# Clearing the attention accumulation table in pieces, inside the edge loop rather than before it

A Trainium2 kernel in raw Bass, reviewed for correctness before it was run.

## The reference

~~~python
import numpy as np
import jax
import jax.numpy as jnp
def _softmax(x, axis=-1):
    return jax.nn.softmax(x, axis=axis)
def _gelu(x):
    return jax.nn.gelu(x, approximate=True)
def _silu(x):
    return jax.nn.silu(x)
def _sigmoid(x):
    return jax.nn.sigmoid(x)
def _layernorm(x, axis=-1, eps=1e-05):
    m = jnp.mean(x, axis=axis, keepdims=True)
    v = jnp.var(x, axis=axis, keepdims=True)
    return (x - m) / jnp.sqrt(v + eps)
def _scatter_add(tgt, idx, src, axis=0):
    return tgt.at[idx].add(src)
def _segment_sum(src, seg, n):
    return jax.ops.segment_sum(src, seg, n)
kernel_name = 'mk_gnn_preln_d2_gnn_r32_1933d9'
def setup_inputs(seed: int=0):
    np.random.seed(seed)
    _w = jnp.asarray
    def _rec_inputs():
        import jax
        import jax.numpy as jnp
        _gk = jax.random.key(seed)
        x = -0.000202 + 1 * jax.random.normal(jax.random.fold_in(_gk, 1), (50000, 128), jnp.float32)
        src = jax.random.randint(jax.random.fold_in(_gk, 2), (50000,), 0, 50000, jnp.int32)
        dst = jnp.minimum((50000 * jax.random.uniform(jax.random.fold_in(_gk, 3), (50000,)) ** 2.0).astype(jnp.int32), 49999)
        _o = jnp.argsort(dst, stable=True)
        src = src[_o]
        dst = dst[_o]
        edge_attr_128 = -4.21973e-05 + 0.999841 * jax.random.normal(jax.random.fold_in(_gk, 12), (50000, 128), jnp.float32)
        return (x, src, dst, edge_attr_128)
    x, src, dst, edge_attr_128 = _rec_inputs()
    def _L0_gnn_setup():
        import jax, jax.numpy as jnp
        import numpy as np
        H = 8
        DH = 16
        D = 128
        EPS_BN = 1e-05
        def _batchnorm(h, gamma, beta):
            mu = h.mean(axis=0)
            var = h.var(axis=0)
            return (h - mu) / jnp.sqrt(var + EPS_BN) * gamma + beta
        def _forward(x, edge_attr, edge_index, Wq, Wk, We, Wv, bn1_g, bn1_b, W1, b1, W2, b2, bn2_g, bn2_b):
            N = x.shape[0]
            src, dst = (edge_index[0], edge_index[1])
            Q_h = (x @ Wq).reshape(N, H, DH)
            K_h = (x @ Wk).reshape(N, H, DH)
            V_h = (x @ Wv).reshape(N, H, DH)
            E_e = (edge_attr @ We).reshape(-1, H, DH)
            score = K_h[src] * Q_h[dst] / np.sqrt(DH) * E_e
            score = jnp.exp(jnp.clip(score.sum(-1, keepdims=True), -5.0, 5.0))
            msg = V_h[src] * score
            wV = jax.ops.segment_sum(msg, dst, num_segments=N)
            Z = jax.ops.segment_sum(score, dst, num_segments=N)
            h_attn = (wV / (Z + 1e-06)).reshape(N, D)
            h = x + h_attn
            h = _batchnorm(h, bn1_g, bn1_b)
            h2 = jax.nn.relu(h @ W1 + b1)
            h2 = h2 @ W2 + b2
            h = h + h2
            h = _batchnorm(h, bn2_g, bn2_b)
            return h
        key = jax.random.key(seed)
        ks = jax.random.split(key, 16)
        N, E = (50000, 18750)
        s = 1.0 / np.sqrt(D)
        inp = {'x': jax.random.normal(ks[0], (N, D), jnp.float32), 'edge_attr': jax.random.normal(ks[1], (E, D), jnp.float32), 'edge_index': jax.random.randint(ks[2], (2, E), 0, N, jnp.int64), 'Wq': jax.random.normal(ks[3], (D, D), jnp.float32) * s, 'Wk': jax.random.normal(ks[4], (D, D), jnp.float32) * s, 'We': jax.random.normal(ks[5], (D, D), jnp.float32) * s, 'Wv': jax.random.normal(ks[6], (D, D), jnp.float32) * s, 'bn1_g': jnp.ones((D,), jnp.float32), 'bn1_b': jnp.zeros((D,), jnp.float32), 'W1': jax.random.normal(ks[7], (D, 2 * D), jnp.float32) * s, 'b1': jnp.zeros((2 * D,), jnp.float32), 'W2': jax.random.normal(ks[8], (2 * D, D), jnp.float32) * (1.0 / np.sqrt(2 * D)), 'b2': jnp.zeros((D,), jnp.float32), 'bn2_g': jnp.ones((D,), jnp.float32), 'bn2_b': jnp.zeros((D,), jnp.float32)}
        return inp
    _L0_gnn_all = _L0_gnn_setup()
    _L0_gnn_in = {k: v for k, v in _L0_gnn_all.items() if k in ('Wq', 'Wk', 'We', 'Wv', 'bn1_g', 'bn1_b', 'W1', 'b1', 'W2', 'b2', 'bn2_g', 'bn2_b')}
    del _L0_gnn_all
    def _L1_gnn_setup():
        import jax, jax.numpy as jnp
        import numpy as np
        N_NODES = 3125
        N_EDGES = 50000
        D_IN = 128
        D_OUT = 128
        key = jax.random.key(seed)
        k1, k2, k3, k4, k5 = jax.random.split(key, 5)
        feature = jax.random.normal(k1, (N_NODES, D_IN), dtype=jnp.float32)
        src = jax.random.randint(k2, (N_EDGES,), 0, N_NODES, dtype=jnp.int32)
        dst = jax.random.randint(k3, (N_EDGES,), 0, N_NODES, dtype=jnp.int32)
        bound = float(np.sqrt(6.0 / (D_IN + D_OUT)))
        W_self = jax.random.uniform(k4, (D_IN, D_OUT), jnp.float32, -bound, bound)
        W_inter = jax.random.uniform(k5, (D_IN, D_OUT), jnp.float32, -bound, bound)
        return {'feature': feature, 'src': src, 'dst': dst, 'W_self': W_self, 'W_inter': W_inter}
    _L1_gnn_all = _L1_gnn_setup()
    _L1_gnn_in = {k: v for k, v in _L1_gnn_all.items() if k in ('W_self', 'W_inter')}
    del _L1_gnn_all
    return {'x': x, 'src': src, 'dst': dst, 'edge_attr_128': edge_attr_128, 'L0_gnn_Wq': _L0_gnn_in['Wq'], 'L0_gnn_Wk': _L0_gnn_in['Wk'], 'L0_gnn_We': _L0_gnn_in['We'], 'L0_gnn_Wv': _L0_gnn_in['Wv'], 'L0_gnn_bn1_g': _L0_gnn_in['bn1_g'], 'L0_gnn_bn1_b': _L0_gnn_in['bn1_b'], 'L0_gnn_W1': _L0_gnn_in['W1'], 'L0_gnn_b1': _L0_gnn_in['b1'], 'L0_gnn_W2': _L0_gnn_in['W2'], 'L0_gnn_b2': _L0_gnn_in['b2'], 'L0_gnn_bn2_g': _L0_gnn_in['bn2_g'], 'L0_gnn_bn2_b': _L0_gnn_in['bn2_b'], 'L1_gnn_W_self': _L1_gnn_in['W_self'], 'L1_gnn_W_inter': _L1_gnn_in['W_inter']}
def reference(x, src, dst, edge_attr_128, L0_gnn_Wq, L0_gnn_Wk, L0_gnn_We, L0_gnn_Wv, L0_gnn_bn1_g, L0_gnn_bn1_b, L0_gnn_W1, L0_gnn_b1, L0_gnn_W2, L0_gnn_b2, L0_gnn_bn2_g, L0_gnn_bn2_b, L1_gnn_W_self, L1_gnn_W_inter):
    import jax
    import jax.numpy as jnp
    def _L0_gnn_ref(x, edge_attr, edge_index, Wq, Wk, We, Wv, bn1_g, bn1_b, W1, b1, W2, b2, bn2_g, bn2_b):
        import jax, jax.numpy as jnp
        import numpy as np
        H = 8
        DH = 16
        D = 128
        EPS_BN = 1e-05
        def _batchnorm(h, gamma, beta):
            mu = h.mean(axis=0)
            var = h.var(axis=0)
            return (h - mu) / jnp.sqrt(var + EPS_BN) * gamma + beta
        def _forward(x, edge_attr, edge_index, Wq, Wk, We, Wv, bn1_g, bn1_b, W1, b1, W2, b2, bn2_g, bn2_b):
            N = x.shape[0]
            src, dst = (edge_index[0], edge_index[1])
            Q_h = (x @ Wq).reshape(N, H, DH)
            K_h = (x @ Wk).reshape(N, H, DH)
            V_h = (x @ Wv).reshape(N, H, DH)
            E_e = (edge_attr @ We).reshape(-1, H, DH)
            score = K_h[src] * Q_h[dst] / np.sqrt(DH) * E_e
            score = jnp.exp(jnp.clip(score.sum(-1, keepdims=True), -5.0, 5.0))
            msg = V_h[src] * score
            wV = jax.ops.segment_sum(msg, dst, num_segments=N)
            Z = jax.ops.segment_sum(score, dst, num_segments=N)
            h_attn = (wV / (Z + 1e-06)).reshape(N, D)
            h = x + h_attn
            h = _batchnorm(h, bn1_g, bn1_b)
            h2 = jax.nn.relu(h @ W1 + b1)
            h2 = h2 @ W2 + b2
            h = h + h2
            h = _batchnorm(h, bn2_g, bn2_b)
            return h
        return _forward(x, edge_attr, edge_index, Wq, Wk, We, Wv, bn1_g, bn1_b, W1, b1, W2, b2, bn2_g, bn2_b)
    def _L1_gnn_ref(feature, src, dst, W_self, W_inter):
        import jax, jax.numpy as jnp
        import numpy as np
        N_NODES = 3125
        N_EDGES = 50000
        D_IN = 128
        D_OUT = 128
        n = feature.shape[0]
        ones = jnp.ones_like(src, dtype=jnp.float32)
        out_deg = jnp.clip(jax.ops.segment_sum(ones, src, num_segments=n), 1.0)
        in_deg = jnp.clip(jax.ops.segment_sum(ones, dst, num_segments=n), 1.0)
        h = feature * (out_deg ** (-0.5))[:, None]
        h_self = jax.ops.segment_sum(h[src], dst, num_segments=n)
        m_inter = h[src] * feature[dst]
        h_inter = jax.ops.segment_sum(m_inter, dst, num_segments=n)
        rst = h_self @ W_self + h_inter @ W_inter
        rst = rst * (in_deg ** (-0.5))[:, None]
        rst = rst + feature @ W_self
        return rst
    edge_index = jnp.stack([src, dst])
    h = jnp.maximum(_layernorm(x, axis=-1), 0.0)
    x = x + _L0_gnn_ref(h, edge_attr_128, edge_index, L0_gnn_Wq, L0_gnn_Wk, L0_gnn_We, L0_gnn_Wv, L0_gnn_bn1_g, L0_gnn_bn1_b, L0_gnn_W1, L0_gnn_b1, L0_gnn_W2, L0_gnn_b2, L0_gnn_bn2_g, L0_gnn_bn2_b)
    h = jnp.maximum(_layernorm(x, axis=-1), 0.0)
    x = x + _L1_gnn_ref(h, src, dst, L1_gnn_W_self, L1_gnn_W_inter)
    return x
_drawn_inputs = setup_inputs
def setup_inputs(seed=0):
    import zlib
    import numpy as np
    out = dict(_drawn_inputs(seed))
    spreads = {'L0_gnn_bn1_g': (1.0, 0.2),
     'L0_gnn_bn1_b': (0.0, 0.384),
     'L0_gnn_b1': (0.0, 0.348),
     'L0_gnn_b2': (0.0, 0.8),
     'L0_gnn_bn2_g': (1.0, 0.2),
     'L0_gnn_bn2_b': (0.0, 0.1)}
    factors = {}
    for name, (base, spread) in spreads.items():
        noise = np.random.default_rng([zlib.crc32(name.encode()), seed]).standard_normal(out[name].shape)
        drawn = base * np.exp(spread * noise) if base else spread * noise
        out[name] = jnp.asarray(drawn.astype(out[name].dtype))
    for name, factor in factors.items():
        out[name] = (out[name] * factor).astype(out[name].dtype)
    return out
~~~

## The kernel before

This version passed the check below.

Parts that the change does not touch are left out, as marked.

~~~python
import concourse.bass as bass
from concourse import mybir
from contextlib import ExitStack
FP32 = mybir.dt.float32
FP16 = mybir.dt.float16
I32 = mybir.dt.int32
ALU = mybir.AluOpType
ACT = mybir.ActivationFunctionType
AX = mybir.AxisListType
P = 128
N = 50000
D = 128
H, DH = 8, 16
EPS = 1e-5
ET = N // P
ER = N - ET * P
EU = ET // 2
NG = 97
NT = 4 * NG
NR, NRC = 112, 3
assert P * NT + NR * NRC == N and EU * 2 == ET
NC = NT + NRC
RING = 6
KEPT = 7 * RING
HI = ET + 2
ROW = 144
WCOL, CCOL = D, D + H
USED = D + H + 1
TROWS = N + P
class Step:
    def __init__(self, eng, index, turn, slot, bank, tail, sizes, ring=1, kept=False):
        self.eng, self.index, self.turn, self.slot, self.tail = eng, index, turn, slot, tail
        self.rows, self.tiles = sizes[1] if tail else sizes[0]
        self.width = self.rows * self.tiles
        self.bank = bank
        self.first = isinstance(index, int) and index == 0
        self.done = self.value(index + 1)
        self.kept = kept
        self.had_moved = not kept and (not isinstance(index, int) or index >= KEPT + ring)
        self.moved_turn = turn - KEPT // ring
    def value(self, x):
        return x if isinstance(x, int) else self.eng.snap(x)
    def had(self, n):
        return not isinstance(self.index, int) or self.index >= n
    def ago(self, n):
        return self.value(self.index + (1 - n)) if self.had(n) else None
    def landed(self, n=1):
        return self.value(self.turn * (16 * n) + 16 * n)
    def landed_before(self, n=1):
        return self.value(self.turn * (16 * n))
    def moved(self, n=1):
        return self.value(self.moved_turn * (16 * n) + 16 * n)
    def moved_before(self, n=1):
        return self.value(self.moved_turn * (16 * n))
def walk(eng, units, ring, stages, sizes, keep=0):
    most = max(lag for lag, _ in stages)
    lap = ring if ring % 2 == 0 else 2 * ring
    def full(u):
        for lag, fn in stages:
            at = u - lag
            if 0 <= at <= units:
                fn(Step(eng, at, at // ring, at % ring, at % 2, at == units, sizes, ring, at < keep))
    def loop(first, turns, kept):
        with eng.Fori(0, turns) as i:
            for part in range(lap):
                for lag, fn in stages:
                    at = first + part - lag
                    fn(Step(eng, i * lap + at, i * (lap // ring) + at // ring, at % ring, at % 2, False,
                            sizes, ring, kept))
    start = 0
    if keep:
# ... lines 72 to 76 left out
        start += turns * lap
    first = keep + most + ring
    first += (units - first) % lap
    for u in range(start, first):
        full(u)
    loop(first, (units - first) // lap, False)
    for u in range(units, units + most + 1):
        full(u)
EDGE_SIZES = ((P, 2), (ER, 1))
NODE_SIZES = ((P, 4), (NR, NRC))
# ... lines 87 to 98 left out
def group_rows(t, s):
    return t[s.index, :, 0:s.width] if s.tail else t[bass.ds(s.index, 1), :, :].rearrange("a p n -> p (a n)")
def stat_cols(t, s):
    return t[:, s.index, :] if s.tail else t[:, bass.ds(s.index, 1), :].rearrange("p a b -> p (a b)")
def wait_stored(eng, sems, first=0):
    for i, s in enumerate(sems):
        eng.wait_ge(s, 16 * len(range(first + i, NG + 1, len(sems))))
def resident_cols(k, s):
    if isinstance(s.index, int):
        return k["resident"][:, s.index, :]
    return k["resident"][:, bass.ds(s.index, 1), :].rearrange("p a n -> p (a n)")
def resident_rows(k, s):
    return resident_cols(k, s).rearrange("p (t f) -> p t f", t=4)
def stage_semaphore(nc, ctx, name):
    sem = nc.alloc_semaphore(name)
    ctx.sems.append(sem)
    return sem
class Stage(ExitStack):
# ... lines 117 to 123 left out
def spread(ap, n):
    a, b = ap.shape
    return ap.unsqueeze(2).broadcast_to([a, b, n])
def build(nc, x, src, dst, edge_attr, Wq, Wk, We, Wv, bn1_g, bn1_b, W1, b1, W2, b2, bn2_g, bn2_b,
          W_self, W_inter, out):
    ctx = ExitStack()
    with ctx:
        def sb(name, shape, dt=FP32):
            return ctx.enter_context(nc.sbuf_tensor(name, shape, dt))
        def dram(name, shape):
            return nc.dram_tensor(name, shape, FP32, kind="Internal").ap()
        k = {}
        k["bank"] = [ctx.enter_context(nc.psum_tensor(f"bank{i}", [P, 512], FP32)) for i in range(8)]
        k["table"] = dram("table", (TROWS, ROW))
        k["sums"] = [dram(f"sums{i}", (TROWS, D)) for i in range(2)]
        k["h1T"] = dram("h1T", (NG + 1, P, 512))
        k["zT"] = dram("zT", (NG + 1, P, 512))
# ... lines 141 to 171 left out
def edge_stages(nc, k, x, src, dst, edge_attr, Wq, Wk, We, Wv, bn1_g, bn1_b, W1, b1, W2, b2, bn2_g,
                bn2_b, W_self, W_inter):
    ctx = Stage(nc)
    with ctx:
        def sb(name, shape, dt=FP32):
            return ctx.enter_context(nc.sbuf_tensor(name, shape, dt))
        def sem(name):
            return stage_semaphore(nc, ctx, name)
        table, ident, dst_f, ends, target = k["table"], k["ident"], k["dst_f"], k["ends"], k["target"]
        src_i = sb("src_i", [P, ET + 1], I32)
        dst_i = sb("dst_i", [P, ET + 1], I32)
# ... lines 183 to 191 left out
        ones = sb("ones", [P, P])
        zero_cols = 2169
        zeros = sb("zeros", [P, zero_cols])
        index = sb("index", [P, 2, 2, 2], I32)
        rows_in = sb("rows_in", [P, 2, 2, 2, D])
# ... lines 197 to 213 left out
        wr = sb("wr", [P, 2, H])
        message = sb("message", [P, 2, 2, ROW])
        same = sb("same", [P, 2, 2, P])
        earlier = sb("earlier", [P, 2, P])
# ... lines 218 to 220 left out
        hot_hi = sb("hot_hi", [P, 2, 2, HI], FP16)
        group = sb("group", [P, 2, 2, ROW])
        add_at = sb("add_at", [P, 2, 2], I32)
        hist = sb("hist", [P, HI])
        histT = sb("histT", [P, 4, P])
        loaded, cleared, const_ready = sem("loaded"), sem("cleared"), sem("const_ready")
        prep, zeros_ready = sem("prep"), sem("zeros_ready")
        index_ready = sem("index_ready")
        landed = [sem(f"landed{i}") for i in range(2)]
        attr_landed = [sem(f"attr_landed{i}") for i in range(2)]
        stats_ready, mv_ready, negmean_ready = sem("stats_ready"), sem("mv_ready"), sem("negmean_ready")
        ln_ready, rstd_ready, h_ready = sem("ln_ready"), sem("rstd_ready"), sem("h_ready")
        turned, attr_turned, dst_turned = sem("turned"), sem("attr_turned"), sem("dst_turned")
        hT_ready, attrT_ready = sem("hT_ready"), sem("attrT_ready")
        same_ready, rank_ready = sem("same_ready"), sem("rank_ready")
        move_ready, target_ready = sem("move_ready"), sem("target_ready")
        hot_ready, counted = sem("hot_ready"), sem("counted")
        products_ready, q_ready = sem("products_ready"), sem("q_ready")
        kq_ready, kqe_ready, raw_ready = sem("kq_ready"), sem("kqe_ready"), sem("raw_ready")
        rr_ready, scaled_ready, clipped_ready = sem("rr_ready"), sem("scaled_ready"), sem("clipped_ready")
        weight_ready, wr_ready, message_ready = sem("weight_ready"), sem("wr_ready"), sem("message_ready")
        grouped, group_ready = sem("grouped"), sem("group_ready")
        rows_added, held = sem("rows_added"), sem("held")
        sums_cleared, weights_loaded = sem("sums_cleared"), sem("weights_loaded")
        hist_ready, hist_turned, histT_ready, degree_stored = (
            sem("hist_ready"), sem("hist_turned"), sem("histT_ready"), sem("degree_stored"))
        bank = k["bank"]
        bank_rows, bank_turned, bank_hist, bank_group = bank[0:4]
        rowsT = bank_rows[:, :].rearrange("p (a e) -> p a e", a=4)
        attr_ps = bank_turned[:, 0:2 * P].rearrange("p (a e) -> p a e", a=2)
        dst_ps = bank_turned[:, 2 * P:4 * P].rearrange("p (a e) -> p a e", a=2)
        kv = [b[:, :].rearrange("p (t a f) -> p t a f", t=2, a=2) for b in bank[4:6]]
        qe = [b[:, :].rearrange("p (t a f) -> p t a f", t=2, a=2) for b in bank[6:8]]
        grp = bank_group[:, 0:2 * ROW].rearrange("p (t f) -> p t f", t=2)
        hist_ps = bank_hist[:, 0:HI]
        histT_ps = bank_rows[:, :].rearrange("p (a e) -> p a e", a=4)
        weight_loads = [
            (k["Wkv"][:, 0:D], Wk), (k["Wkv"][:, D:2 * D], Wv), (k["Wq"][:, :], Wq), (k["We"][:, :], We),
            (k["W1"][:, :], W1), (k["W2"][:, :, :], W2.rearrange("(c p) n -> p c n", p=P)),
            (k["Ws"][:, :], W_self), (k["Wi"][:, :], W_inter),
        ] + [(k["b1"][:, c:c + 1], b1[c * D:(c + 1) * D].rearrange("(p o) -> p o", o=1)) for c in range(2)
        ] + [(k[name][:, :], v.rearrange("(p o) -> p o", o=1)) for name, v in
             (("b2", b2), ("g1", bn1_g), ("be1", bn1_b), ("g2", bn2_g), ("be2", bn2_b))]
        index_loads = [
            (t[:, 0:ET], v[0:P * ET].rearrange("(p t) -> p t", p=P)) for t, v in ((src_i, src), (dst_i, dst))
        ] + [(t[0:ER, ET:ET + 1], v[P * ET:N].rearrange("(p t) -> p t", t=1))
             for t, v in ((src_i, src), (dst_i, dst))]
        with nc.Block() as block:
            @block.sync
            def _(sp):
                for to, of in index_loads:
                    sp.dma_start(to, of).then_inc(loaded, 16)
                sp.wait_ge(zeros_ready, 1)
                flat = table.rearrange("r f -> (r f)").rearrange("(p c n) -> p c n", p=P, n=zero_cols)
                sp.dma_start(flat, zeros[:, :].unsqueeze(1).broadcast_to([P, TROWS * ROW // P // zero_cols,
                                                                          zero_cols])).then_inc(cleared, 16)
                sp.wait_ge(cleared, 16)
            @block.gpsimd
            def _(pool):
                nc.gpsimd.iota(count_i[:, :], pattern=[[1, HI]], base=0, channel_multiplier=0)\
                    .then_inc(const_ready, 1)
                nc.gpsimd.iota(prow_i[:, :], pattern=[[1, 1]], base=N, channel_multiplier=1)\
                    .then_inc(const_ready, 1)
                pool.wait_ge(prep, 1)
                nc.gpsimd.affine_select(out=ident[:, :], in_=ones[:, :], compare_op=ALU.is_equal, fill=0.0,
                                        base=0, pattern=[[-1, P]], channel_multiplier=1)\
                    .then_inc(const_ready, 1)
                nc.gpsimd.affine_select(out=before[:, :], in_=ones[:, :], compare_op=ALU.is_gt, fill=0.0,
                                        base=0, pattern=[[-1, P]], channel_multiplier=1)\
                    .then_inc(const_ready, 1)
            @block.scalar
            def _(act):
                for to, of in weight_loads:
                    act.dma_start(to, of).then_inc(weights_loaded, 16)
                act.wait_ge(weights_loaded, 16 * len(weight_loads))
            @block.vector
            def _(dve):
                dve.memset(zeros[:, :], 0.0).then_inc(zeros_ready, 1)
                dve.memset(ones[:, :], 1.0).then_inc(prep, 1)
                dve.memset(message[:, :, :, USED:ROW], 0.0).then_inc(prep, 1)
                dve.memset(message[:, :, :, CCOL:CCOL + 1], 1.0).then_inc(prep, 1)
                dve.memset(k["eps"][:, :], EPS).then_inc(prep, 1)
                dve.wait_ge(const_ready, 2)
                dve.tensor_copy(count_h[:, :], count_i[:, :])
                dve.tensor_copy(spare_row[:, :], prow_i[:, :]).then_inc(prep, 1)
                dve.wait_ge(loaded, 16 * len(index_loads))
                for rows, c0, c1 in ((P, 0, ET), (ER, ET, ET + 1)):
                    a = slice(0, rows), slice(c0, c1)
                    dve.tensor_copy(ends[a[0], a[1], 0], src_i[a])
                    dve.tensor_copy(ends[a[0], a[1], 1], dst_i[a])
                    dve.tensor_copy(dst_f[a], dst_i[a])
                    dve.tensor_scalar(bits[a], src_i[a], P - 1, None, ALU.bitwise_and).then_inc(prep, 1)
                dve.wait_ge(prep, 7)
                for rows, c0, c1 in ((P, 0, ET), (ER, ET, ET + 1)):
                    a = slice(0, rows), slice(c0, c1)
                    dve.tensor_copy(src_lo[a], bits[a])
                    dve.tensor_scalar(spare[a], dst_f[a], -1.0, spare_row[0:rows, :], ALU.mult, ALU.add)\
                        .then_inc(prep, 1)
                dve.wait_ge(prep, 9)
                for rows, c0, c1 in ((P, 0, ET), (ER, ET, ET + 1)):
                    a = slice(0, rows), slice(c0, c1)
                    dve.tensor_scalar(bits[a], src_i[a], 7, None, ALU.logical_shift_right).then_inc(prep, 1)
                dve.wait_ge(prep, 11)
                for rows, c0, c1 in ((P, 0, ET), (ER, ET, ET + 1)):
                    a = slice(0, rows), slice(c0, c1)
                    dve.tensor_copy(src_hi[a], bits[a]).then_inc(prep, 1)
        with nc.Block() as block:
            @block.sync
            def _(sp):
                def load_attr(s):
                    free = s.ago(2)
                    if s.had(2):
                        sp.wait_ge(attr_turned, free)
                    sp.dma_start(attr[0:s.rows, s.slot, 0:s.tiles, :], edge_rows(edge_attr, s))\
                        .then_inc(attr_landed[s.slot], 16)
                def clear_sums(s):
                    rows, parts = (TROWS - 2 * P * EU, (TROWS - 2 * P * EU) // 2) if s.tail else (2 * P, P)
                    r0 = s.value(s.index * (2 * P))
                    for t in k["sums"]:
                        part = t[r0:r0 + rows, :] if s.tail else t[bass.ds(r0, rows), :]
                        sp.dma_start(part.rearrange("(p r) d -> p (r d)", r=2), zeros[0:parts, 0:2 * D])\
                            .then_inc(sums_cleared, 16)
                walk(sp, EU, 2, [(0, load_attr), (0, clear_sums)], EDGE_SIZES)
                sp.wait_ge(sums_cleared, 32 * (EU + 1))
            @block.gpsimd
            def _(pool):
                def hold(*waits):
                    for sem_, value in waits:
                        pool.wait_ge(sem_, value)
                    pool.sem_inc(held, 1)
                def gather(s, j):
                    for end in range(2):
                        pool.indirect_dma_start(
                            rows_in[0:s.rows, s.slot, j, end, :], None, x,
                            bass.IndirectOffsetOnAxis(index[0:s.rows, s.slot, j, end:end + 1], 0))\
                            .then_inc(landed[s.slot], 16)
                def add(s, j):
                    pool.indirect_dma_start(
                        table, bass.IndirectOffsetOnAxis(add_at[0:s.rows, s.slot, j:j + 1], 0),
                        group[0:s.rows, s.slot, j, :], None, compute_op=ALU.add).then_inc(rows_added, 16)
                def gather_first(s):
                    free = s.ago(2)
                    waits = [(index_ready, s.done)]
                    if s.had(2):
                        waits.append((h_ready, free))
                    hold(*waits)
                    gather(s, 0)
                def gather_second(s):
                    if s.tiles > 1:
                        gather(s, 1)
                def add_first(s):
                    last = s.value(s.index * 32)
                    waits = [(group_ready, s.done)]
                    if not s.first:
                        waits.append((rows_added, last))
                    hold(*waits)
                    add(s, 0)
                def add_second(s):
                    last = s.value(s.index * 32 + 16)
                    if s.tiles > 1:
                        hold((rows_added, last))
                        add(s, 1)
                walk(pool, EU, 2, [(0, gather_first), (4, add_first), (0, gather_second), (4, add_second)],
                     EDGE_SIZES)
                pool.wait_ge(rows_added, 32 * EU + 16)
            @block.vector
            def _(dve):
                def hold(*waits):
                    for sem_, value in waits:
                        dve.wait_ge(sem_, value)
                    dve.sem_inc(held, 1)
                def make_index(s):
                    landed_value = s.value(s.turn * 64)
                    if s.had(2):
                        hold((landed[s.slot], landed_value))
                    t0 = s.index * 2
                    part = (ends[0:s.rows, t0:t0 + s.tiles, :] if s.tail
                            else ends[:, bass.ds(t0, 2), :])
                    dve.tensor_copy(index[0:s.rows, s.slot, 0:s.tiles, :], part).then_inc(index_ready, 1)
                def stats(s):
                    full = s.value(s.turn * 64 + (32 if s.tail else 64))
                    dve.wait_ge(landed[s.slot], full)
                    for a in range(2 * s.tiles):
                        last = dve.bn_stats(stat[0:s.rows, s.slot, a, :],
                                            rows_in[0:s.rows, s.slot, a // 2, a % 2, :])
                    last.then_inc(stats_ready, 1)
                def mean_var(s):
                    n, r = 2 * s.tiles, s.rows
                    hold((stats_ready, s.done))
                    for a in range(n):
                        last = dve.bn_aggr(mv[0:r, s.slot, a, :], stat[0:r, s.slot, a, :])
                    last.then_inc(mv_ready, 1)
                    dve.tensor_copy(dst_now[0:r, s.slot, 0:s.tiles], cols(dst_f, s, 2))
                    dve.wait_ge(mv_ready, s.done)
                    dve.tensor_scalar(negmean[0:r, s.slot, 0:n], mv[0:r, s.slot, 0:n, 0], -1.0, None,
                                      ALU.mult).then_inc(negmean_ready, 1)
                def score_and_compare(s):
                    r, n = s.rows, s.tiles
                    free, next_turned = s.ago(2), s.value(s.index + 2)
                    dve.wait_ge(dst_turned, s.done)
                    if not s.tail:
                        dve.wait_ge(attr_turned, next_turned)
                    if s.had(2):
# ... lines 424 to 459 left out
                def messages(s):
# ... lines 461 to 469 left out
                    hold((target_ready, s.done))
                    part = (target[0:r, t0:t0 + n] if s.tail else target[:, bass.ds(t0, 2)])
                    dve.tensor_copy(add_at[0:r, s.slot, 0:n], part)
                    dve.wait_ge(wr_ready, s.done)
# ... lines 474 to 479 left out
                def one_hots(s):
# ... lines 481 to 485 left out
                    for j in range(s.tiles):
                        t = s.index * 2 + j
                        lo = src_lo[0:r, t:t + 1] if s.tail else src_lo[0:r, bass.ds(t, 1)]
                        hi = src_hi[0:r, t:t + 1] if s.tail else src_hi[0:r, bass.ds(t, 1)]
                        dve.tensor_scalar(hot_lo[0:r, s.slot, j, :], count_h[0:r, 0:P], lo, None,
                                          ALU.is_equal)
                        last = dve.tensor_scalar(hot_hi[0:r, s.slot, j, :], count_h[0:r, :], hi, None,
                                                 ALU.is_equal)
                    last.then_inc(hot_ready, 1)
                walk(dve, EU, 2, [(4, score_and_compare), (2, stats), (2, one_hots), (4, messages),
                                  (2, mean_var), (0, make_index)], EDGE_SIZES)
                dve.wait_ge(counted, EU + 1)
                dve.tensor_copy(hist[:, :], hist_ps).then_inc(hist_ready, 1)
                dve.wait_ge(hist_turned, 1)
# ... lines 500 to 504 left out
            def _(act):
# ... lines 506 to 528 left out
                def evacuate(s):
                    r, n = s.rows, s.tiles
                    prev = s.ago(1)
                    act.wait_ge(attr_turned, s.done)
                    if not s.first:
                        act.wait_ge(same_ready, prev)
                    act.activation(attrT[:, s.slot, 0:n, 0:r], attr_ps[:, 0:n, 0:r], ACT.Copy)\
# ... lines 536 to 539 left out
                def group_sums(s):
                    r, n = s.rows, s.tiles
                    act.wait_ge(grouped, s.done)
                    act.activation(group[0:r, s.slot, 0:n, :], grp[0:r, 0:n, :], ACT.Copy)\
                        .then_inc(group_ready, 1)
                walk(act, EU, 2, [(0, norm), (2, group_sums), (0, evacuate), (1, weights), (0, queries)],
                     EDGE_SIZES)
                act.wait_ge(histT_ready, 1)
                for c in range(4):
# ... lines 549 to 553 left out
            def _(pe):
                def turn_dst(s):
# ... lines 556 to 558 left out
                    pe.wait_ge(attrT_ready, s.done)
                    if not s.first:
                        pe.wait_ge(same_ready, prev)
                    for j in range(s.tiles):
                        last = pe.transpose(dst_ps[:, j, 0:r],
                                            dst_now[0:r, s.slot, j:j + 1].broadcast_to([r, P]),
                                            ident[0:r, 0:r])
                    last.then_inc(dst_turned, 1)
                def turn(s):
# ... lines 568 to 573 left out
                    pe.wait_ge(h_ready, s.done)
                    if not s.first:
                        pe.wait_ge(hT_ready, prev)
                    for a in range(2 * n):
# ... lines 578 to 594 left out
                def group_up(s):
                    r = s.rows
                    prev = s.ago(1)
                    pe.wait_ge(message_ready, s.done)
                    if not s.first:
                        pe.wait_ge(group_ready, prev)
                    for j in range(s.tiles):
# ... lines 602 to 604 left out
                def count(s):
                    r = s.rows
                    pe.wait_ge(hot_ready, s.done)
                    for j in range(s.tiles):
                        last = pe.matmul(hist_ps, hot_lo[0:r, s.slot, j, :], hot_hi[0:r, s.slot, j, :],
                                         start=s.first and j == 0, stop=s.tail)
                    last.then_inc(counted, 1)
                walk(pe, EU, 2, [(2, group_up), (1, turn_dst), (0, turn), (0, product), (0, count)],
                     EDGE_SIZES)
                pe.wait_ge(hist_ready, 1)
                pe.wait_ge(hT_ready, EU + 1)
                for c in range(4):
                    w = min(P, ET + 1 - c * P)
# ... lines 618 to 636 left out
def residual_stage(nc, k, x):
    ctx = Stage(nc)
    with ctx:
        def sb(name, shape, dt=FP32):
            return ctx.enter_context(nc.sbuf_tensor("b_" + name, shape, dt))
        def sem(name):
            return stage_semaphore(nc, ctx, "b_" + name)
        R = RING
        xg = sb("xg", [P, R, 4, D])
        acc = sb("acc", [P, R, 4, ROW])
        stat = sb("stat", [P, R, 4, 6])
        mv = sb("mv", [P, R, 4, 2])
# ... lines 649 to 668 left out
        with nc.Block() as block:
            @block.sync
            def _(sp):
                def load(s):
# ... lines 673 to 677 left out
                    if s.had(R):
                        sp.wait_ge(attn_ready, free)
                    sp.dma_start(acc[0:s.rows, s.slot, 0:s.tiles, :], node_rows(k["table"], s))\
                        .then_inc(acc_landed[s.slot], 16)
                def store(s):
# ... lines 683 to 685 left out
                    sp.dma_start(group_rows(k["h1T"], s), h1T[:, s.slot, 0:s.width])\
                        .then_inc(h1T_stored[s.slot], 16)
                walk(sp, NG, R, [(0, load), (5, store)], NODE_SIZES, KEPT)
                wait_stored(sp, h1T_stored, KEPT)
            @block.gpsimd
            def _(pool):
                def residual(s):
# ... lines 693 to 695 left out
                    pool.tensor_tensor(
                        attn[0:r, s.slot, 0:n, :].rearrange("p t (h d) -> p t h d", h=H),
                        acc[0:r, s.slot, 0:n, 0:D].rearrange("p t (h d) -> p t h d", h=H),
                        weight_inv[0:r, s.slot, 0:n, :].unsqueeze(3).broadcast_to([r, n, H, DH]), ALU.mult)\
                        .then_inc(attn_ready, 1)
                    pool.wait_ge(h_ready, s.done)
# ... lines 702 to 704 left out
                    pool.tensor_tensor(h1[0:r, s.slot, 0:n, :], h[0:r, s.slot, 0:n, :],
                                       attn[0:r, s.slot, 0:n, :], ALU.add).then_inc(h1_ready, 1)
                walk(pool, NG, R, [(0, residual)], NODE_SIZES)
            @block.vector
            def _(dve):
# ... lines 710 to 736 left out
                def measure(s):
                    dve.wait_ge(h1T_ready, s.done)
                    if not s.tail:
                        dve.sem_inc(held, 1)
                    of = resident_cols(k, s) if s.kept else h1T[:, s.slot, 0:s.width]
                    dve.bn_stats(stat_cols(k["bn1"], s), of).then_inc(h1T_measured, 1)
                walk(dve, NG, R, [(1, norm_shift), (0, stats), (4, measure)], NODE_SIZES, KEPT)
            @block.scalar
            def _(act):
# ... lines 746 to 764 left out
                def evacuate(s):
                    act.wait_ge(turned, s.done)
                    if s.kept:
                        act.sem_inc(act_held, 1)
                        to = resident_cols(k, s)
                    else:
                        to = h1T[:, s.slot, 0:s.width]
                    if s.had_moved:
# ... lines 773 to 775 left out
                    act.activation(to, banks[s.bank][:, 0:s.width], ACT.Copy).then_inc(h1T_ready, 1)
                walk(act, NG, R, [(1, norm), (0, norm_scale), (3, evacuate)], NODE_SIZES, KEPT)
            @block.tensor
            def _(pe):
                def turn(s):
# ... lines 781 to 788 left out
                    last.then_inc(turned, 1)
                walk(pe, NG, R, [(0, turn)], NODE_SIZES)
def bn_tiles(sb, sem):
    return ([sb("mean_var", [P, 2])] + [sb(n, [P, 1]) for n in ("bn_log", "std_inv", "bn_scale", "bn_shift")],
            [sem(n) for n in ("aggregated", "logged", "inverted", "bn_scaled", "bn_ready")])
def mlp_stage(nc, k):
    ctx = Stage(nc)
    with ctx:
        def sb(name, shape, dt=FP32):
            return ctx.enter_context(nc.sbuf_tensor("c_" + name, shape, dt))
        def sem(name):
            return stage_semaphore(nc, ctx, "c_" + name)
        R = RING
# ... lines 802 to 814 left out
        with nc.Block() as block:
            @block.sync
            def _(sp):
# ... lines 818 to 825 left out
                def store(s):
# ... lines 827 to 831 left out
                    sp.dma_start(to, z[:, s.slot, 0:w]).then_inc(stored[s.slot], 16)
                walk(sp, NG, RING, [(0, load), (3, store)], NODE_SIZES, KEPT)
                wait_stored(sp, stored, KEPT)
            @block.scalar
            def _(act):
                norm_constants(k, act, None, k["bn1"], k["g1"], k["be1"], tiles, sems)[0]()
                act.wait_ge(sems[4], 1)
                def normed(s):
                    w = s.width
                    if not s.kept:
                        act.wait_ge(landed[s.slot], s.moved())
                    if s.had(R):
                        act.wait_ge(z_ready, s.ago(R))
                    if s.kept:
                        act.sem_inc(act_held, 1)
                    of = resident_cols(k, s) if s.kept else h1T[:, s.slot, 0:w]
                    act.activation(y[:, s.slot, 0:w], of, ACT.Identity,
                                   bias=tiles[4][:, :], scale=tiles[3][:, :]).then_inc(y_ready, 1)
                def hidden_first(s):
# ... lines 851 to 854 left out
                    act.activation(hidden[:, s.slot, 0, 0:w], up[s.bank][0][:, 0:w], ACT.Relu,
                                   bias=k["b1"][:, 0:1]).then_inc(hid0_ready, 1)
                walk(act, NG, RING, [(0, normed), (1, hidden_first)], NODE_SIZES, KEPT)
            @block.vector
            def _(dve):
# ... lines 860 to 867 left out
                def output(s):
# ... lines 869 to 872 left out
                    if s.kept:
                        dve.sem_inc(held, 1)
                    to = resident_cols(k, s) if s.kept else z[:, s.slot, 0:w]
                    dve.scalar_tensor_tensor(to, down[s.bank][:, 0:w], k["b2"][:, :],
                                             y[:, s.slot, 0:w], ALU.add, ALU.add).then_inc(z_ready, 1)
                    dve.wait_ge(z_ready, s.done)
                    if not s.tail:
                        dve.sem_inc(held, 1)
                    dve.bn_stats(stat_cols(k["bn2"], s), to).then_inc(z_measured, 1)
                walk(dve, NG, RING, [(1, hidden_second), (2, output)], NODE_SIZES, KEPT)
            @block.tensor
            def _(pe):
# ... lines 885 to 895 left out
                def contract(s):
# ... lines 897 to 904 left out
                    last.then_inc(down_ready, 1)
                walk(pe, NG, RING, [(0, expand), (1, contract)], NODE_SIZES)
def normed_stage(nc, k, x):
    ctx = Stage(nc)
    with ctx:
        def sb(name, shape, dt=FP32):
            return ctx.enter_context(nc.sbuf_tensor("d_" + name, shape, dt))
        def sem(name):
            return stage_semaphore(nc, ctx, "d_" + name)
        R = RING
# ... lines 915 to 942 left out
        with nc.Block() as block:
            @block.sync
            def _(sp):
                flat = k["degree"].rearrange("a p -> (a p)")
                sp.dma_start(out_deg[:, 0:NT], flat[0:P * NT].rearrange("(p t) -> p t", p=P))\
                    .then_inc(deg_landed, 16)
                sp.dma_start(out_deg[0:NR, NT:NC], flat[P * NT:N].rearrange("(p t) -> p t", p=NR))\
                    .then_inc(deg_landed, 16)
                def load(s):
                    w = s.width
                    free = s.ago(R)
                    if not s.kept:
                        if s.had(R):
                            sp.wait_ge(zn_ready, free)
# ... lines 957 to 962 left out
                def store(s):
                    if not s.kept:
                        sp.wait_ge(x2_ready, s.done)
                        sp.dma_start(node_rows(k["x2"], s), x2[0:s.rows, s.slot, 0:s.tiles, :])\
                            .then_inc(x2_stored[s.slot], 16)
                    sp.wait_ge(g_ready, s.done)
                    sp.dma_start(node_rows(k["g"], s), g[0:s.rows, s.slot, 0:s.tiles, :])\
                        .then_inc(g_stored[s.slot], 16)
                walk(sp, NG, RING, [(0, load), (5, store)], NODE_SIZES, KEPT)
                wait_stored(sp, x2_stored, KEPT)
                wait_stored(sp, g_stored)
# ... lines 974 to 1073 left out
def convolution_stage(nc, k):
    ctx = Stage(nc)
    with ctx:
        def sb(name, shape, dt=FP32):
            return ctx.enter_context(nc.sbuf_tensor("e_" + name, shape, dt))
        def sem(name):
            return stage_semaphore(nc, ctx, "e_" + name)
# ... lines 1081 to 1093 left out
        with nc.Block() as block:
            @block.gpsimd
            def _(pool):
                def hold(*waits):
                    for sem_, value in waits:
                        pool.wait_ge(sem_, value)
                    pool.sem_inc(held, 1)
                def gather(s):
                    free = s.ago(2)
                    waits = [(index_ready, s.done)]
                    if s.had(2):
                        waits.append((grouped, free))
                    hold(*waits)
                    for j in range(s.tiles):
                        pool.indirect_dma_start(
# ... lines 1109 to 1111 left out
                def add(s):
                    last = s.value(s.index * 16)
                    for j in range(s.tiles):
                        waits = [(group_ready, s.done), (target_ready, s.done)]
                        if not s.first:
                            waits.append((rows_added[j], last))
                        hold(*waits)
                        pool.indirect_dma_start(
                            k["sums"][j], bass.IndirectOffsetOnAxis(add_at[0:s.rows, s.slot, j:j + 1], 0),
                            group[0:s.rows, s.slot, j, :], None, compute_op=ALU.add)\
                            .then_inc(rows_added[j], 16)
                walk(pool, EU, 2, [(0, gather), (2, add)], EDGE_SIZES)
                pool.wait_ge(rows_added[0], 16 * (EU + 1))
                pool.wait_ge(rows_added[1], 16 * EU)
            @block.vector
            def _(dve):
# ... lines 1128 to 1197 left out
def output_stage(nc, k, out):
    ctx = Stage(nc)
    with ctx:
        def sb(name, shape, dt=FP32):
            return ctx.enter_context(nc.sbuf_tensor("f_" + name, shape, dt))
        def sem(name):
            return stage_semaphore(nc, ctx, "f_" + name)
        R = RING
# ... lines 1206 to 1348 left out
_INS = ["x", "src", "dst", "edge_attr_128", "L0_gnn_Wq", "L0_gnn_Wk", "L0_gnn_We", "L0_gnn_Wv",
        "L0_gnn_bn1_g", "L0_gnn_bn1_b", "L0_gnn_W1", "L0_gnn_b1", "L0_gnn_W2", "L0_gnn_b2",
        "L0_gnn_bn2_g", "L0_gnn_bn2_b", "L1_gnn_W_self", "L1_gnn_W_inter"]
def kernel(**inputs):
# ... lines 1353 to 1358 left out
    for name in _INS:
        a = _np.ascontiguousarray(inputs[name])
        arrays[f"in_{name}_dram"] = a
        args.append(nc.dram_tensor(f"in_{name}_dram", a.shape, _mybir.dt.from_np(a.dtype), kind="ExternalInput").ap())
    args.append(nc.dram_tensor("out_0_dram", (N, D), FP32, kind="ExternalOutput").ap())
# ... lines 1364 to 1367 left out
~~~

## The change

The edge stage needs the DRAM table zeroed before messages are accumulated into it. Instead of one large DMA that the whole setup block waits for, the clear becomes thirteen pieces that the sync engine issues during the first three edge units, between the edge-attribute loads and the clears of the sums. A short throttle limits how many pieces are queued at once, so the attribute loads are not stuck behind them. The first accumulating DMA waits for the full clear, which is thereby hidden behind the first gathers and projections.

~~~diff
--- before.py
+++ after.py
@@ -21,8 +21,9 @@
 assert P * NT + NR * NRC == N and EU * 2 == ET
 NC = NT + NRC
 RING = 6
 KEPT = 7 * RING
+CLEARING = 3
 HI = ET + 2
 ROW = 144
 WCOL, CCOL = D, D + H
 USED = D + H + 1
@@ -269,13 +270,8 @@
             @block.sync
             def _(sp):
                 for to, of in index_loads:
                     sp.dma_start(to, of).then_inc(loaded, 16)
-                sp.wait_ge(zeros_ready, 1)
-                flat = table.rearrange("r f -> (r f)").rearrange("(p c n) -> p c n", p=P, n=zero_cols)
-                sp.dma_start(flat, zeros[:, :].unsqueeze(1).broadcast_to([P, TROWS * ROW // P // zero_cols,
-                                                                          zero_cols])).then_inc(cleared, 16)
-                sp.wait_ge(cleared, 16)
             @block.gpsimd
             def _(pool):
                 nc.gpsimd.iota(count_i[:, :], pattern=[[1, HI]], base=0, channel_multiplier=0)\
                     .then_inc(const_ready, 1)
@@ -332,16 +328,27 @@
                     if s.had(2):
                         sp.wait_ge(attr_turned, free)
                     sp.dma_start(attr[0:s.rows, s.slot, 0:s.tiles, :], edge_rows(edge_attr, s))\
                         .then_inc(attr_landed[s.slot], 16)
+                flat = table.rearrange("r f -> (r f)").rearrange("(p c n) -> p c n", p=P, n=2 * zero_cols)
+                pieces = TROWS * ROW // P // (2 * zero_cols)
+                def clear_table(s):
+                    if not isinstance(s.index, int) or s.index >= CLEARING:
+                        return
+                    for c in range(s.index * pieces // CLEARING, (s.index + 1) * pieces // CLEARING):
+                        if c >= 2:
+                            sp.wait_ge(cleared, 16 * (c - 1))
+                        sp.dma_start(flat[:, c, :].rearrange("p (a n) -> p a n", a=2),
+                                     zeros[:, :].unsqueeze(1).broadcast_to([P, 2, zero_cols]))\
+                            .then_inc(cleared, 16)
                 def clear_sums(s):
                     rows, parts = (TROWS - 2 * P * EU, (TROWS - 2 * P * EU) // 2) if s.tail else (2 * P, P)
                     r0 = s.value(s.index * (2 * P))
                     for t in k["sums"]:
                         part = t[r0:r0 + rows, :] if s.tail else t[bass.ds(r0, rows), :]
                         sp.dma_start(part.rearrange("(p r) d -> p (r d)", r=2), zeros[0:parts, 0:2 * D])\
                             .then_inc(sums_cleared, 16)
-                walk(sp, EU, 2, [(0, load_attr), (0, clear_sums)], EDGE_SIZES)
+                walk(sp, EU, 2, [(0, load_attr), (0, clear_table), (0, clear_sums)], EDGE_SIZES)
                 sp.wait_ge(sums_cleared, 32 * (EU + 1))
             @block.gpsimd
             def _(pool):
                 def hold(*waits):
@@ -370,9 +377,11 @@
                         gather(s, 1)
                 def add_first(s):
                     last = s.value(s.index * 32)
                     waits = [(group_ready, s.done)]
-                    if not s.first:
+                    if s.first:
+                        waits.append((cleared, 16 * (TROWS * ROW // P // (2 * zero_cols))))
+                    else:
                         waits.append((rows_added, last))
                     hold(*waits)
                     add(s, 0)
                 def add_second(s):
~~~

## The check

The check is the build for the chip, then a run in the instruction-level simulator with its race detector on. The run must end, and the outputs must be finite and agree with the reference within bounds. The ways it can end:

A. it passes
B. a data race: two accesses to the same memory (SBUF, PSUM or DRAM) that nothing orders, a PSUM bank conflict among them
C. a semaphore race: a wait that different increments can meet, or an increment or clear that is not ordered with a wait and can change what the wait sees
D. deadlock or hang: instructions wait on each other for ever, whether the build finds the cycle, the simulator stops, or the run times out
E. NaN or inf turns up in an output or on the way
F. wrong values: finite, but they differ from the reference by more than the check allows
G. a read of memory that was never written or still holds another tile's data, or an access out of bounds
H. the build refuses the kernel: no space, an operand or instruction that the hardware rules do not allow, or a check of the builder such as low-precision accumulation
I. the chip stops the program with an error

## The review, before the run

**Coverage of the table.** `TROWS * ROW` is 50128 × 144 = 7,218,432, or 56,394 elements per partition row of `flat`. With `n=2 * zero_cols` = 4338 this gives exactly 13 pieces. The bounds `s.index * pieces // CLEARING` give 0–3, 4–7 and 8–12, so each piece is issued once. Source and destination are both [128, 2, 2169]. Safe.

**Which trips run `clear_table`.** EU is 195. The sync walk has lag 0 and ring 2, so `first` is 2 and then 3 after the parity adjustment. Units 0, 1 and 2 are unrolled with integer indices. The loop starts at 3 with register indices and returns early, and the tail index 195 also returns. `CLEARING = 3` fits exactly.

**Table clear against accumulates.** The only table writers in this block are the clears and the Pool adds. `add_first` at index 0 is unrolled, since the Pool walk's loop starts at 7. It waits for `cleared` at 16 × 13 = 208, the sum of every increment, so it implies that all pieces have landed. Later adds follow through `rows_added`. Safe.

**Reads of `zeros`.** The wait on `zeros_ready` is gone, so the memset is ordered only by the end of the first block. The passing version already relies on that boundary: `ident` comes from Pool and PE uses it in the next block, with no visible wait between. `zeros` is only read afterwards, and Pool's wait for 208 keeps the clears inside the stage. Safe.

**Deadlock.** Pool holds at add 0 until sync has passed unit 2. Sync at unit 2 needs `attr_turned` at 1. PE's `turn(0)` supplies that from the first attribute load, with no add involved. The throttle waits only on DMAs already issued. No cycle.

**The throttle, the least trustworthy place.** Before piece `c` the sync engine runs `sp.wait_ge(cleared, 16 * (c - 1))`. At c = 2, pieces 0 and 1 have both been issued with `.then_inc(cleared, 16)`, and nothing orders their completions. The wait is for 16 while 32 is outstanding. Piece 0 alone, piece 1 alone, or a mixture of their per-engine increments can meet it.

At c = 3 the wait is for 32 with 48 issued, and this repeats up to c = 12, which waits for 176 with 192 issued. Each of these eleven waits is below the total issued, so none identifies the DMA it waited for.

The Trainium skill's page "DMA: Bandwidth & Descriptors" says that completion is not FIFO per issuing engine. It also says that two DMAs in flight on one semaphore can fill each other's count, and it asks for one semaphore per in-flight slot.

No data depends on this throttle: destinations are disjoint and the source is constant, so values would come out right. The wait itself is still ambiguous, which a semaphore race detector reports without needing a data conflict.

The rest of the visible code avoids this shape. `attr_landed`, `acc_landed` and `x2_stored` have one semaphore per slot. `rows_added` is either serialised or kept one per table. `loaded`, `weights_loaded` and `sums_cleared` are waited on only at their full totals. The new wait is the only visible partial wait with two DMAs outstanding on its semaphore. Two semaphores alternating by `c % 2`, or a wait for `16 * c`, would close it.

**Numerics and build.** No arithmetic changed. The access patterns are of the kind already used, with a zero-stride source and a contiguous DRAM destination. No SBUF is added.

Chances: A 0.24, B 0.04, C 0.66, D 0.02, E 0.01, F 0.01, G 0.01, H 0.01, I 0.00.

Forecast: C

## The result

The version failed with a semaphore race.

~~~text
SemaphoreRace: SP (I-133) waits for semaphore $101 cleared >= 16, which can be met by SP (I-130) (incremented it to 16) and also by SP (I-131) (incremented it to 32): on hardware the wait may pass after either.
~~~

## The repair

A later version passed the same check. Against the failing version:

~~~diff
--- before.py
+++ after.py
@@ -186,18 +186,20 @@
         src_hi = sb("src_hi", [P, ET + 1])
         spare = sb("spare", [P, ET + 1])
         spare_row = sb("spare_row", [P, 1])
         count_i = sb("count_i", [P, HI], I32)
         count_h = sb("count_h", [P, HI], FP16)
         prow_i = sb("prow_i", [P, 1], I32)
         before = sb("before", [P, P])
         ones = sb("ones", [P, P])
         zero_cols = 2169
+        pieces = TROWS * ROW // P // zero_cols
+        assert pieces % 2 == 0 and pieces * zero_cols * P == TROWS * ROW
         zeros = sb("zeros", [P, zero_cols])
         index = sb("index", [P, 2, 2, 2], I32)
         rows_in = sb("rows_in", [P, 2, 2, 2, D])
         attr = sb("attr", [P, 2, 2, D])
         stat = sb("stat", [P, 2, 4, 6])
         mv = sb("mv", [P, 2, 4, 2])
         negmean = sb("negmean", [P, 2, 4])
         lnvar = sb("lnvar", [P, 2, 4])
         rstd = sb("rstd", [P, 2, 4])
@@ -218,19 +220,20 @@
         earlier = sb("earlier", [P, 2, P])
         rank = sb("rank", [P, 2])
         move = sb("move", [P, 2])
         hot_lo = sb("hot_lo", [P, 2, 2, P], FP16)
         hot_hi = sb("hot_hi", [P, 2, 2, HI], FP16)
         group = sb("group", [P, 2, 2, ROW])
         add_at = sb("add_at", [P, 2, 2], I32)
         hist = sb("hist", [P, HI])
         histT = sb("histT", [P, 4, P])
-        loaded, cleared, const_ready = sem("loaded"), sem("cleared"), sem("const_ready")
+        loaded, const_ready = sem("loaded"), sem("const_ready")
+        cleared = [sem(f"cleared{i}") for i in range(2)]
         prep, zeros_ready = sem("prep"), sem("zeros_ready")
         index_ready = sem("index_ready")
         landed = [sem(f"landed{i}") for i in range(2)]
         attr_landed = [sem(f"attr_landed{i}") for i in range(2)]
         stats_ready, mv_ready, negmean_ready = sem("stats_ready"), sem("mv_ready"), sem("negmean_ready")
         ln_ready, rstd_ready, h_ready = sem("ln_ready"), sem("rstd_ready"), sem("h_ready")
         turned, attr_turned, dst_turned = sem("turned"), sem("attr_turned"), sem("dst_turned")
         hT_ready, attrT_ready = sem("hT_ready"), sem("attrT_ready")
         same_ready, rank_ready = sem("same_ready"), sem("rank_ready")
@@ -323,29 +326,28 @@
         with nc.Block() as block:
             @block.sync
             def _(sp):
                 def load_attr(s):
                     free = s.ago(2)
                     if s.had(2):
                         sp.wait_ge(attr_turned, free)
                     sp.dma_start(attr[0:s.rows, s.slot, 0:s.tiles, :], edge_rows(edge_attr, s))\
                         .then_inc(attr_landed[s.slot], 16)
-                flat = table.rearrange("r f -> (r f)").rearrange("(p c n) -> p c n", p=P, n=2 * zero_cols)
-                pieces = TROWS * ROW // P // (2 * zero_cols)
+                flat = table.rearrange("r f -> (r f)").rearrange("(p c n) -> p c n", p=P, n=zero_cols)
                 def clear_table(s):
                     if not isinstance(s.index, int) or s.index >= CLEARING:
                         return
                     for c in range(s.index * pieces // CLEARING, (s.index + 1) * pieces // CLEARING):
                         if c >= 2:
-                            sp.wait_ge(cleared, 16 * (c - 1))
-                        sp.dma_start(flat[:, c, :].rearrange("p (a n) -> p a n", a=2),
-                                     zeros[:, :].unsqueeze(1).broadcast_to([P, 2, zero_cols]))\
-                            .then_inc(cleared, 16)
+                            sp.wait_ge(cleared[c % 2], 16 * (c // 2))
+                        sp.dma_start(flat[:, c, :].rearrange("p (a n) -> p a n", a=1),
+                                     zeros[:, :].unsqueeze(1).broadcast_to([P, 1, zero_cols]))\
+                            .then_inc(cleared[c % 2], 16)
                 def clear_sums(s):
                     rows, parts = (TROWS - 2 * P * EU, (TROWS - 2 * P * EU) // 2) if s.tail else (2 * P, P)
                     r0 = s.value(s.index * (2 * P))
                     for t in k["sums"]:
                         part = t[r0:r0 + rows, :] if s.tail else t[bass.ds(r0, rows), :]
                         sp.dma_start(part.rearrange("(p r) d -> p (r d)", r=2), zeros[0:parts, 0:2 * D])\
                             .then_inc(sums_cleared, 16)
                 walk(sp, EU, 2, [(0, load_attr), (0, clear_table), (0, clear_sums)], EDGE_SIZES)
                 sp.wait_ge(sums_cleared, 32 * (EU + 1))
@@ -373,19 +375,19 @@
                     hold(*waits)
                     gather(s, 0)
                 def gather_second(s):
                     if s.tiles > 1:
                         gather(s, 1)
                 def add_first(s):
                     last = s.value(s.index * 32)
                     waits = [(group_ready, s.done)]
                     if s.first:
-                        waits.append((cleared, 16 * (TROWS * ROW // P // (2 * zero_cols))))
+                        waits += [(sem_, 16 * (pieces // 2)) for sem_ in cleared]
                     else:
                         waits.append((rows_added, last))
                     hold(*waits)
                     add(s, 0)
                 def add_second(s):
                     last = s.value(s.index * 32 + 16)
                     if s.tiles > 1:
                         hold((rows_added, last))
                         add(s, 1)
~~~

## Which parts matter

Each of these was run through the same check:

- only the part of the repair at lines 195 to 195 (from `zeros = sb("zeros", [P, zero_cols])`) of the failing version: failed with a semaphore race, as before
- only the part of the repair at lines 339 to 342 (from `sp.wait_ge(cleared, 16 * (c - 1))`) of the failing version: was refused by the build ("AssertionError: in_.size() = 277632, out.size() = 555264 in_.shape = (128, 1, 2169), out.shape = (128, 1, 4338) /   line 350, in _: walk(sp, EU, 2, [(0, load_attr), (0, clear_table), (0, clear_sums)], EDGE_SIZES) /   line 82, in walk: full(u)")
- the repair without its part at lines 332 to 333 (from `flat = table.rearrange("r f -> (r f)").rearrange("(p c n) -> p c n", p`) of the failing version: was refused by the build ("AssertionError: in_.size() = 277632, out.size() = 555264 in_.shape = (128, 1, 2169), out.shape = (128, 1, 4338) /   line 353, in _: walk(sp, EU, 2, [(0, load_attr), (0, clear_table), (0, clear_sums)], EDGE_SIZES) /   line 82, in walk: full(u)")
- the repair without its part at lines 339 to 342 (from `sp.wait_ge(cleared, 16 * (c - 1))`) of the failing version: was refused by the build ("ValueError: Cannot solve for n in group ["a", "n"]. input_dims = [["p"], ["a", "n"]], input_shape = [128, 2169], assignments = {"a": 2} /   line 352, in _: walk(sp, EU, 2, [(0, load_attr), (0, clear_table), (0, clear_sums)], EDGE_SIZES) /   line 82, in walk: full(u)")

## Why

`clear_table` sends every piece of the table clear to one semaphore, `cleared`. From the third piece on it waits for a count below what has already been issued:

`if c >= 2:` / `sp.wait_ge(cleared, 16 * (c - 1))`

The table has 50128 × 144 elements, or 56,394 per partition row of `flat`. With `n=2 * zero_cols` = 4338 that is 13 pieces, and unit 0 issues `range(0, 4)`, pieces 0 to 3.

Before piece 2, pieces 0 and 1 have both been issued, each with `.then_inc(cleared, 16)`, so 32 is outstanding and the wait asks for 16. Only `c == 2` gives the value 16, so the message's wait is the one before piece 2. The two DMAs that can meet it, in the tool's words "incremented it to 16" and "incremented it to 32", are pieces 0 and 1.

The Trainium skill's page "DMA: Bandwidth & Descriptors" says that DMA completion is not FIFO per issuing engine. Nothing in the code orders the two either. A count of 16 can therefore mean piece 0 landed, piece 1 landed, or a mixture of their per-engine increments. The same shape recurs at each `c` up to 12 (176 asked for, 192 issued). The tool's message names the first of the eleven.

The repair makes `cleared` a list of two semaphores and chooses by `c % 2`, both in `.then_inc(cleared[c % 2], 16)` and in `sp.wait_ge(cleared[c % 2], 16 * (c // 2))`. Before piece `c`, exactly `c // 2` pieces have been issued on that semaphore, so each wait asks for its full issued total. Only one set of completions can meet it, while up to two pieces may still be in flight. This cures the ambiguity and does not merely silence the check.

Pool's first add must follow the new layout: `waits += [(sem_, 16 * (pieces // 2)) for sem_ in cleared]`. That is 16 × 13 = 208 on each semaphore, all 26 pieces.

The repair also halves the piece size, so 13 pieces become 26, with `a=1` in place of `a=2`. An even count gives both semaphores equal totals, which the new `assert` states. It does not bear on which DMA a wait names. Keeping 13 pieces, with seven on one semaphore and six on the other and matching totals in `add_first`, should also work (not run).

The part runs separate little. Adding only the outer `pieces` and its assert failed with the semaphore race as before. `clear_table` still uses the local `pieces` there, and its waits are unchanged.

The other three runs were refused by the build for mismatched shapes: 277632 against 555264 elements, or a grouping with `a=2` that 2169 columns cannot satisfy. They show that `flat` and the DMA lines must change together in the repair's piece size. They say nothing about the race, and no run isolates the two semaphores from the smaller pieces.

The smallest change the evidence suggests is to wait for `16 * c` on the single semaphore (not run). It would leave only one piece in flight from piece 2 on.

## On a chip

On a chip the wait could pass after either DMA, since the skill's DMA page says completions are not FIFO and that DMAs sharing a semaphore can fill each other's count. By the code this would only change the pacing of the clears: destinations are disjoint, the source is constant zeros, and the first add waits for the full 208. No wrong value is expected from it, though no chip run is shown.

## The review in hindsight

The review forecast C and named the line and the mechanism. The step that decided it was to set each wait against the total already issued: "The wait is for 16 while 32 is outstanding. Piece 0 alone, piece 1 alone, or a mixture of their per-engine increments can meet it." The tool reported that same pair of values.

It also kept two questions apart that are easily merged. It showed that no data depends on the throttle and still held that the wait was ambiguous. Of its two suggested cures, alternating semaphores by `c % 2` is what the repair does, together with smaller pieces. The other, waiting for `16 * c`, was not run. Its clearance of the final wait for 208, the absence of a cycle and the dropped `zeros_ready` wait fits the repaired version, which keeps that structure and passes. No real flaw stands out.

## What to carry to other kernels

When one large DMA is split into a throttled series, compare every wait with the total already issued on its semaphore at that point. If two DMAs are in flight on it and the wait asks for more than the earlier, finished DMAs added but less than the total, either, or a mixture of their increments, may meet it, even when issued in order from one engine. Give each in-flight slot its own semaphore, and update the final consumer to wait for the full total on each. That no data depends on the wait does not make it pass the check.
